# A change to a kernel

A Trainium2 kernel in raw Bass. Each change is traced through the code before it is run; then its result is given, and at the end why.

## The inputs

From the reference program:

~~~python
kernel_name = 'mk_metaformer_d1_conv_nhwc128_5a493d'
~~~

The reference program's inputs, by name, type and shape:

~~~text
x: float32 [1, 384, 384, 128]
L0_conv_mask: float32 [1, 384, 384]
L0_conv_norm_w: float32 [128]
L0_conv_norm_b: float32 [128]
L0_conv_W_left: float32 [128, 128]
L0_conv_W_right: float32 [128, 128]
L0_conv_W_left_gate: float32 [128, 128]
L0_conv_W_right_gate: float32 [128, 128]
L0_conv_W_out_gate: float32 [128, 128]
L0_conv_out_norm_w: float32 [128]
L0_conv_out_norm_b: float32 [128]
L0_conv_W_out: float32 [128, 128]
L0_ffn_gate_w: float32 [64, 128]
L0_ffn_gate_b: float32 [64]
L0_ffn_weight1: float32 [64, 129, 512]
L0_ffn_weight2: float32 [64, 513, 128]
~~~

## The kernel

This version passes the check below. Parts that the changes do not touch are left out, as marked.

~~~python
import concourse.bass as bass
from concourse import mybir
from contextlib import ExitStack
def metaformer_layer_kernel(
    nc: bass.Bass,
    x: bass.AP,
    mask: bass.AP,
    norm_w: bass.AP,
    norm_b: bass.AP,
    W_left: bass.AP,
    W_right: bass.AP,
    W_left_gate: bass.AP,
    W_right_gate: bass.AP,
    W_out_gate: bass.AP,
    out_norm_w: bass.AP,
    out_norm_b: bass.AP,
    W_out: bass.AP,
    gate_w: bass.AP,
    gate_b: bass.AP,
    weight1: bass.AP,
    weight2: bass.AP,
    out: bass.AP,
):
# ... lines 24 to 27 left out
    ALU = mybir.AluOpType
    ACT = mybir.ActivationFunctionType
    AX = mybir.AxisListType
    ds = bass.ds
    P = 128
    N = x.shape[1]
    D = x.shape[3]
    E = gate_w.shape[0]
    HF = weight1.shape[2]
    K = 8
    S = N * N
    NBLK = N // P
    TB = 8
    TU = TB // 2
    RB = N // TB
    NB = NBLK * RB
    CB = P // TB
    NCH = NB // CB
    EPS_C = 1e-6
    EPS = 1e-5
    HC = HF // P
    XG = 8
    EG = E // 2
# ... lines 51 to 55 left out
    with ctx:
        def sb(name, shape, dt):
            return ctx.enter_context(nc.sbuf_tensor(name, shape, dt))
        def pb(name, shape, dt):
            return ctx.enter_context(nc.psum_tensor(name, shape, dt))
        def sem(name):
            return ctx.enter_context(nc.semaphore(name))
        sides = nc.dram_tensor("sides", (2, NBLK, NBLK, P, D * P), bf16, kind="Internal").ap()
        arena = sb("arena", [P, 4 * D * P], bf16)
        stage = arena[:, :].rearrange("k (c s d i) -> k c s d i", c=2, s=2, d=D)
        right_res = arena[:, 0:2 * D * P].rearrange("k (t d j) -> k t d j", t=2, d=D)
        tri = arena[:, 2 * D * P:4 * D * P].rearrange("j (c i d) -> j c i d", c=2, i=P)
# ... lines 68 to 74 left out
        def piece(*shape):
            n = 1
            for v in shape:
                n *= v
            flat = work[:, at[0]:at[0] + n]
            at[0] += n
            names = "abc"[:len(shape)]
            return flat.rearrange(f"p ({' '.join(names)}) -> p {' '.join(names)}",
                                  **{k: v for k, v in zip(names, shape)})
        tout = piece(2, TB, D)
        xin = piece(2, TB, D)
        xh, xnt, on, gated, tt = (piece(2, TU * D) for _ in range(5))
# ... lines 87 to 103 left out
        bst = sb("bst", [P, 2 * TB, 6], fp32)
        tmp = sb("tmp", [P, 3, 2 * TB], fp32)
        sm = sb("sm", [P, 2, 2, TB], fp32)
        xst = sb("xst", [P, 2, 2, TB], fp32)
        sm2 = sb("sm2", [P, 2, 2 * TB], fp32)
# ... lines 109 to 116 left out
        def carve(shape, dt=fp32):
            n = 1
            for v in shape:
                n *= v
            at = used[0]
            used[0] += n
            flat = work[:, at:at + n]
            if dt != fp32:
                flat = flat.bitcast(dt)
            if len(shape) == 2:
                return flat.rearrange("p (a b) -> p a b", a=shape[0])
            return flat
# ... lines 129 to 148 left out
        V_PICKED, V_VAR, V_U, V_PT, V_OE, V_NEW = 16, 83, 84, 89, 96, 97
# ... lines 150 to 188 left out
        b_triout = sem("b_triout")
        b_bn = sem("b_bn")
        b_s1 = sem("b_s1")
        b_s2 = sem("b_s2")
        b_sm = sem("b_sm")
        b_arg = sem("b_arg")
        b_ost = sem("b_ost")
        b_ost1 = sem("b_ost1")
        b_on = sem("b_on")
        b_on1 = sem("b_on1")
        b_otp = sem("b_otp")
        b_onw = sem("b_onw")
        b_gated = sem("b_gated")
        b_y = sem("b_y")
        b_t = sem("b_t")
        b_rst = sem("b_rst")
# ... lines 205 to 238 left out
        def live(n):
            return not isinstance(n, int) or 0 <= n < NB
        def await_(eng, s, v):
            if not isinstance(v, int) or v > 0:
                eng.wait_ge(s, v)
        def pass_on(eng, s):
            eng.sem_inc(s, 1)
        def rows_of(b):
            return ds((b % RB) * TB, TB)
        def cols_of(b):
            return ds((b // RB) * P, P)
        block = ctx.enter_context(nc.Block())
        @block.sync
        def _(sp):
# ... lines 253 to 261 left out
            def load_x(b, slot):
                await_(sp, a_xh, 2 * (b - 4) + 2)
                sp.dma_start(x_slots[slot], x3[rows_of(b), cols_of(b), :].rearrange("i j d -> j i d")
                             ).then_inc(a_x[slot], 16)
            def load_xs(lo, hi):
                with sp.Fori(lo // 4, hi // 4) as q:
                    for slot in range(4):
                        load_x(4 * q + slot, slot)
# ... lines 270 to 272 left out
            def store_side(c, side, quarter, stored):
                n = D * P // 4
                sp.dma_start(sides[ds(side, 1), c // NBLK, c % NBLK, :, quarter * n:(quarter + 1) * n
                                   ].rearrange("s k n -> k (s n)"),
                             stage[:, (c + 1) % 2, ds(side, 1), quarter * D // 4:(quarter + 1) * D // 4, :
                                   ].rearrange("k s d i -> k (s d i)")).then_inc(stored, 16)
# ... lines 279 to 298 left out
            for quarter in range(4):
                store_side(NCH - 1, 1, quarter, a_last[1])
            def load_lr(eb, par, resident):
                c = eb // CB
                jb, ib = c // NBLK, c % NBLK
                at = (eb % CB) * TB * P
                await_(sp, b_tri, 2 * (eb - 2) + 2)
                sp.dma_start(lr[:, par, 0:3, :, :].rearrange("k q d i -> k q (d i)"),
                             sides[0, :, ds(ib, 1), :, ds(at, TB * P)].rearrange("t o k n -> k (t o) n")
                             ).then_inc(b_lr[par], 16)
                sp.dma_start(lr[:, par, 3, :, :].rearrange("k d i -> k (d i)"),
                             sides[1, 2, ds(jb, 1), :, ds(at, TB * P)].rearrange("o k n -> k (o n)")
                             ).then_inc(b_lr[par], 16)
                if resident:
                    sp.dma_start(right_res[:, :, ds((eb % CB) * TB, TB), :].rearrange("k t d j -> k t (d j)"),
                                 sides[1, 0:2, ds(jb, 1), :, ds(at, TB * P)].rearrange("t o k n -> k (t o) n")
                                 ).then_inc(b_res[par], 16)
            def load_x2(b, par):
                await_(sp, b_xh, 2 * (b - 2) + 2)
                pass_on(sp, s_sp)
                for h in range(2):
                    await_(sp, b_t, 2 * (b - 2) + h + 1)
                    pass_on(sp, s_sp)
                    sp.dma_start(xin[:, par, h * TU:(h + 1) * TU, :],
                                 x3[ds((b % RB) * TB + h * TU, TU), cols_of(b), :].rearrange("i j d -> j i d")
                                 ).then_inc(b_x[par][h], 16)
            def store_t(b, par):
                sp.wait_ge(b_t, 2 * b + 2)
                sp.dma_start(out3[rows_of(b), cols_of(b), :].rearrange("i j d -> j i d"), tout[:, par, :, :]
                             ).then_inc(b_store[par], 16)
            load_lr(0, 0, False)
            load_lr(1, 1, False)
            for quarter in range(4):
                store_side(NCH - 1, 0, quarter, a_last[0])
            load_x2(0, 0)
            load_x2(1, 1)
            with sp.Fori(1, CB // 2 + 1) as eb_2:
                for par in range(2):
                    load_lr(2 * eb_2 + par, par, False)
            sp.wait_ge(a_last[0], 64)
            sp.wait_ge(a_last[1], 64)
            LA = CB + 2
            for lo, hi, resident in [(0, 30, False), (30, 46, True), (46, 78, False), (78, 94, True),
                                     (94, NB - LA, False)]:
                with sp.Fori(lo // 2, hi // 2) as b_2:
                    b = 2 * b_2
                    for par in range(2):
                        load_lr(b + par + LA, par, resident)
                        load_x2(b + par + 2, par)
                        store_t(b + par, par)
            for b in range(NB - LA, NB - CB):
                load_x2(b + 2, b % 2)
                store_t(b, b % 2)
            def load_layer1(e, slot, s_load):
                sp.dma_start(experts[:, ds(slot, 1), 0, :].rearrange("d e h -> d (e h)"),
                             weight1[ds(e, 1), 0:D, :].rearrange("e d h -> d (e h)")).then_inc(s_load, 16)
            def load_layer2(e, slot, s_load):
                sp.dma_start(experts[:, ds(slot, 1), 1, :].rearrange("p e (c o) -> p (e c) o", c=HC),
                             weight2[ds(e, 1), 0:HF, :].rearrange("e (c h) o -> h (e c) o", c=HC)
                             ).then_inc(s_load, 16)
            sp.wait_ge(b_tri, 2 * NB)
            sp.wait_ge(b_on, NB - CB)
            sp.wait_ge(b_on1, NB - CB)
            def early_experts(q):
                for k in range(3):
                    load_layer1(3 * q + k, 3 * q + k, c_early)
                    load_layer2(3 * q + k, 3 * q + k, c_early)
            with sp.Fori(0, CB // 2 - 1) as q:
                early_experts(q)
                for par in range(2):
                    b = 2 * q + NB - CB + par
                    load_x2(b + 2, par)
                    store_t(b, par)
            early_experts(CB // 2 - 1)
            store_t(NB - 2, 0)
            store_t(NB - 1, 1)
            sp.wait_ge(b_on, NB)
            sp.wait_ge(b_on1, NB)
            with sp.Fori(0, XG) as e:
                load_layer1(3 * XG + e, 3 * XG + e, c_w3)
                load_layer2(3 * XG + e, 3 * XG + e, c_w3)
            sp.wait_ge(b_exp, NB)
            for par in range(2):
                sp.wait_ge(b_store[par], 16 * NB // 2)
# ... lines 383 to 388 left out
            for k in range(4):
                sp.wait_ge(c_l1, k + 1)
                with sp.Fori(0, XG) as e:
                    load_layer1(EG + k * XG + e, k * XG + e, c_w1[k])
            for k in range(4):
                sp.wait_ge(c_l2, k + 1)
                with sp.Fori(0, XG) as e:
                    load_layer2(EG + k * XG + e, k * XG + e, c_w2[k])
            sp.wait_ge(c_scatter, 64)
        @block.gpsimd
        def _(pool):
# ... lines 400 to 404 left out
            def norm_x(b, par, slot):
# ... lines 406 to 408 left out
                nc.gpsimd.tensor_scalar(xst[:, par, 1, :], sm[:, par, 1, :], (1.0 + EPS) / D, EPS * EPS_C,
                                        ALU.mult, ALU.add).then_inc(a_arg, 1)
                nc.gpsimd.tensor_scalar(xst[:, par, 0, :], sm[:, par, 0, :], -0.5, 0.0,
                                        ALU.mult, ALU.add)
# ... lines 413 to 417 left out
                for h in range(2):
                    await_(pool, a_tp, 2 * (b - 1) + h + 1)
                    pass_on(pool, s_pool)
                    for t in range(TU):
                        n = h * TU + t
                        last = nc.gpsimd.tensor_scalar(xh[:, h, t * D:(t + 1) * D], x_slots[slot][:, n, :],
                                                       xst[:, par, 0, n:n + 1], xst[:, par, 1, n:n + 1],
                                                       ALU.add, ALU.mult)
                    last.then_inc(a_xh, 1)
            pool.wait_ge(s_const, 1)
            for b in range(4):
                norm_x(b, b % 2, b)
            with pool.Fori(1, NB // 4) as q:
                for slot in range(4):
                    norm_x(4 * q + slot, slot % 2, slot)
            pool.wait_ge(a_keep, NB)
            def norm_x2(b, par, h):
# ... lines 435 to 438 left out
                if isinstance(b, int) and b == 0:
                    pool.wait_ge(a_tp, 2 * NB - 1 + h)
                else:
                    pool.wait_ge(b_xtp, 2 * (b - 1) + h + 1)
                pass_on(pool, s_pool)
                for t in range(TU):
                    n = h * TU + t
                    last = nc.gpsimd.tensor_scalar(xh[:, h, t * D:(t + 1) * D], xin[:, par, n, :],
                                                   xst[:, par, 0, n:n + 1], xst[:, par, 1, n:n + 1],
                                                   ALU.add, ALU.mult)
                last.then_inc(b_xh, 1)
            def batch_stats(b, par):
                pool.wait_ge(b_sm, b + 2)
                await_(pool, b_lgs, 2 * (b - 2))
                await_(pool, b_on, b)
                await_(pool, b_on1, b)
                pass_on(pool, s_pool)
                nc.gpsimd.tensor_scalar(st2[:, par, 1, :], sm2[:, 1, :], 1.0 / D, EPS, ALU.mult, ALU.add
                                        ).then_inc(b_arg, 1)
                nc.gpsimd.tensor_scalar(ost[:, par, 0, :], sm2[:, 0, TB:2 * TB], -0.5, 0.0, ALU.mult, ALU.add)
                pool.wait_ge(b_arg, b + 2)
                nc.gpsimd.tensor_tensor(tst[:, par, 1, :], tst[:, par, 1, :], mhalf[:, :], ALU.pow
                                        ).then_inc(b_rst, 1)
                nc.gpsimd.tensor_tensor(ost[:, par, 1, :], ost[:, par, 1, :], mhalf[:, :], ALU.pow
                                        ).then_inc(b_ost, 1)
                pool.wait_ge(b_ost, b + 2)
                nc.gpsimd.tensor_tensor(ost[:, par, 2, :], ost[:, par, 0, :], ost[:, par, 1, :], ALU.mult
                                        ).then_inc(b_ost1, 1)
            def step(b, par):
                if live(b + 1):
                    norm_x2(b + 1, 1 - par, 0)
                batch_stats(b, par)
                if live(b + 1):
                    norm_x2(b + 1, 1 - par, 1)
# ... lines 473 to 475 left out
            for b in range(4):
                step(b, b % 2)
            with pool.Fori(2, NB // 2 - 1) as b_2:
                step(2 * b_2, 0)
                step(2 * b_2 + 1, 1)
            for b in range(NB - 2, NB + 1):
                step(b, b % 2)
            pool.wait_ge(b_exp, NB)
            for par in range(2):
# ... lines 485 to 494 left out
            pool.wait_ge(c_v, V_VAR)
            nc.gpsimd.tensor_scalar(rst4[:, :], mv4[:, :, 1], 1.0, EPS, ALU.mult, ALU.add).then_inc(c_pool, 1)
            pool.wait_ge(c_pool, 1)
            nc.gpsimd.tensor_tensor(rst4[:, :], rst4[:, :], mhalf[:, 0:4], ALU.pow).then_inc(c_pool, 1)
# ... lines 499 to 512 left out
        def _(pe):
# ... lines 514 to 528 left out
            def transpose_x(u, h):
                pe.wait_ge(a_xh, u + 1)
                await_(pe, a_xn, u - 1)
                for t in range(TU):
                    last = nc.tensor.transpose(bank[h][:, t * P:(t + 1) * P], xh[:, h, t * D:(t + 1) * D],
                                               ident[:, :])
                last.then_inc(a_tp, 1)
            def project(u, h):
                pe.wait_ge(a_xn, u + 1)
                for t in range(TU):
                    await_(pe, a_side, 4 * (u - 1) + t + 1)
                    nc.tensor.matmul(bank[2 + t][:, :], xnt[:, h, t * P:(t + 1) * P], w_lr,
                                     start=True, stop=True).then_inc(a_lr, 1)
            pe.wait_ge(s_wcopy, 17)
            transpose_x(0, 0)
# ... lines 544 to 557 left out
            bxo = [bx, bo]
            def triangle(eb, par, h, resident):
                if h == 0:
                    pe.wait_ge(b_lr[par], 32 * (eb // 2) + 32)
                    if resident:
                        pe.wait_ge(b_res[par], (eb // (NBLK * CB) - 1) * (16 * CB // 2) + 16 * ((eb % CB) // 2) + 16)
                await_(pe, b_triout, 2 * eb + h)
                for q in range(TU):
                    dd = h * TU + q
                    d = (eb % CB) * TB + dd
                    o = be[:, q * P:(q + 1) * P]
                    for k in range(2):
                        nc.tensor.matmul(o, right_res[:, k, ds(d, 1), :].rearrange("k o j -> k (o j)"),
                                         lr[:, par, k, dd, :], start=(k == 0), stop=False)
                    last = nc.tensor.matmul(o, lr[:, par, 3, dd, :], lr[:, par, 2, dd, :], start=False, stop=True)
                last.then_inc(b_tri, 1)
            def transpose_x2(b, h):
                pe.wait_ge(b_xh, 2 * b + h + 1)
                if h == 0:
                    await_(pe, b_tt, 2 * (b - 1))
                else:
                    await_(pe, b_onw, 2 * b)
                for t in range(TU):
                    last = nc.tensor.transpose(bxo[h][:, t * P:(t + 1) * P], xh[:, h, t * D:(t + 1) * D],
                                               ident[:, :])
                last.then_inc(b_xtp, 1)
            def gate(b, h):
                pe.wait_ge(b_xn, 2 * b + h + 1)
                await_(pe, b_gated, 2 * (b - 1) + h + 1)
                nc.tensor.matmul(bg[h][:, :], w_og[:, :], xnt[:, h, :], start=True, stop=True).then_inc(b_gate, 1)
            def transpose_on(b, h):
                pe.wait_ge(b_on1 if h else b_on, b + 1)
                if h == 0:
                    pe.wait_ge(b_xn, 2 * b + 2)
                else:
                    pe.wait_ge(b_onw, 2 * b + 1)
                for t in range(TU):
                    last = nc.tensor.transpose(bo[:, t * P:(t + 1) * P], on[:, h, t * D:(t + 1) * D], ident[:, :])
                last.then_inc(b_otp, 1)
            def project_out(b, h):
                pe.wait_ge(b_gated, 2 * b + h + 1)
                await_(pe, b_t, 2 * b + h)
                for t in range(TU):
                    last = nc.tensor.matmul(by[:, t * D:(t + 1) * D], gated[:, h, t * P:(t + 1) * P], w_o[:, :],
                                            start=True, stop=True)
                last.then_inc(b_y, 1)
            def transpose_t(b, par, h):
                pe.wait_ge(b_t, 2 * b + h + 1)
                if h == 0:
                    pe.wait_ge(b_xn, 2 * NB if isinstance(b, int) and b == NB - 1 else 2 * b + 3)
                else:
                    pe.wait_ge(b_tt, 2 * b + 1)
                for t in range(TU):
                    last = nc.tensor.transpose(bx[:, t * P:(t + 1) * P], tout[:, par, h * TU + t, :], ident[:, :])
                last.then_inc(b_ttp, 1)
            def logits(b, h):
                pe.wait_ge(b_tt, 2 * b + h + 1)
                await_(pe, b_lgs, 2 * b + h)
                for t in range(TU):
                    at = (h * TU + t) * E
                    last = nc.tensor.matmul(bl[:, at:at + E], tt[:, h, t * P:(t + 1) * P], g_c[:, :],
                                            start=True, stop=True)
                last.then_inc(b_logit, 1)
            def transpose_logits(b):
                pe.wait_ge(b_lgs, 2 * b + 2)
                await_(pe, b_exp, b)
                for h in range(2):
                    for q in range(2):
                        at = (2 * h + q) * P
                        last = nc.tensor.transpose(blt[:, at:at + P], lgs[:, h, 2 * q * E:(2 * q + 2) * E],
                                                   ident[:, :])
                last.then_inc(b_ltp, 1)
            def step(b, par, tri=False, resident=False):
                if tri:
                    triangle(b + CB, par, 0, resident)
                if live(b):
                    transpose_x2(b, 1)
                if live(b - 2):
                    transpose_logits(b - 2)
                if live(b):
                    gate(b, 0)
                if live(b - 1):
                    transpose_t(b - 1, 1 - par, 0)
                if live(b):
                    transpose_on(b, 0)
                if tri:
                    triangle(b + CB, par, 1, resident)
                if live(b):
                    gate(b, 1)
                if live(b - 1):
                    transpose_t(b - 1, 1 - par, 1)
                if live(b):
                    transpose_on(b, 1)
                if live(b - 1):
                    logits(b - 1, 0)
                if live(b):
                    project_out(b, 0)
                if live(b - 1):
                    logits(b - 1, 1)
                if live(b + 1):
                    transpose_x2(b + 1, 0)
                if live(b):
                    project_out(b, 1)
            pe.wait_ge(a_side, 8 * NB)
            pe.wait_ge(b_resfirst, 64)
            for eb in range(2):
                for h in range(2):
                    triangle(eb, eb, h, False)
            with pe.Fori(1, CB // 2) as eb_2:
                for par in range(2):
                    for h in range(2):
                        triangle(2 * eb_2 + par, par, h, False)
            transpose_x2(0, 0)
            for b in range(4):
                step(b, b % 2, True)
            for lo, hi, tri_on, resident in [(4, 32, True, False), (32, 48, True, True), (48, 80, True, False),
                                             (80, 96, True, True), (96, 128, True, False),
                                             (128, NB - 2, False, False)]:
                with pe.Fori(lo // 2, hi // 2) as b_2:
                    for par in range(2):
                        step(2 * b_2 + par, par, tri_on, resident)
            for b in range(NB - 2, NB + 2):
                step(b, b % 2)
            pe.wait_ge(c_v, V_DIAG)
            pe.wait_ge(c_iota, 2)
            nc.tensor.matmul(bank[2][:, :], ones[0:E, 0:P], diag[0:E, :], start=True, stop=True).then_inc(c_row, 1)
            for s in range(4):
                pe.wait_ge(c_v, V_U + s)
# ... lines 686 to 688 left out
            for g in range(2):
                rows_g = slice(g * EG, (g + 1) * EG)
                for e in range(EG):
                    if e % XG == 0:
                        if g == 0:
                            pe.wait_ge(c_early, 3 * XG * 32)
                            if e == 3 * XG:
                                pe.wait_ge(c_w3, XG * 32)
                        else:
                            pe.wait_ge(c_w1[e // XG], XG * 16)
                    last = nc.tensor.matmul(bank[4][rows_g, :], pooled_d[:, g, e * EG:(e + 1) * EG],
# ... lines 700 to 723 left out
        def _(act):
            nw, nb_, ow, ob = (cols[:, n:n + 1] for n in range(4))
            def out_of_x(u, h):
                act.wait_ge(a_tp, u + 1)
                await_(act, a_lr, 4 * (u - 1))
                nc.scalar.activation(xnt[:, h, :], bank[h][:, :], ACT.Identity, bias=nb_, scale=nw
                                     ).then_inc(a_xn, 1)
            def sigmoids(u, h):
                for j in range(2):
                    for t in range(2):
                        act.wait_ge(a_lr, 4 * u + 2 * j + t + 1)
                        await_(act, a_side, 4 * (u - 1) + 2 * j + t + 1)
                        nc.scalar.activation(sig[:, j, t, :], bank[2 + 2 * j + t][:, 2 * D:4 * D], ACT.Sigmoid
                                             ).then_inc(a_sig, 1)
            act.wait_ge(s_wload, 16 * 14)
            act.wait_ge(s_wcopy, 17)
            out_of_x(0, 0)
            for b in range(2):
# ... lines 742 to 744 left out
                sigmoids(2 * b + 1, 1)
            with act.Fori(2, NB - 1, 1) as b:
                out_of_x(2 * b + 1, 1)
                sigmoids(2 * b, 0)
                out_of_x(2 * b + 2, 0)
                sigmoids(2 * b + 1, 1)
            out_of_x(2 * NB - 1, 1)
            sigmoids(2 * NB - 2, 0)
            sigmoids(2 * NB - 1, 1)
            bx, bg, be, bo, blt = bank[0], bank[1:3], bank[3], bank[4], bank[7]
            bxo = [bx, bo]
            def out_of_triangle(b, h, reused):
                eb = b + CB
                act.wait_ge(b_tri, 2 * eb + h + 1)
                if reused:
                    act.wait_ge(b_on, CB * (b // CB))
                nc.scalar.activation(
                    tri[:, ds((eb // CB + 1) % 2, 1), :, ds((eb % CB) * TB + h * TU, TU)].rearrange(
                        "j o i d -> j (o i) d"),
                    be[:, :].rearrange("j (d i) -> j i d", d=TU), ACT.Copy).then_inc(b_triout, 1)
            def norm_o1(b, par):
                act.wait_ge(b_ost1, b + 1)
                await_(act, b_otp, 2 * b)
                for t in range(TU):
                    n = TU + t
                    last = nc.scalar.activation(
                        on[:, 1, t * D:(t + 1) * D],
                        tri[:, ds((b // CB + 1) % 2, 1), ds((b % CB) * TB + n, 1), :].rearrange(
                            "j o i d -> j (o i d)"),
                        ACT.Identity, bias=ost[:, 1 - par, 2, n:n + 1], scale=ost[:, 1 - par, 1, n:n + 1])
                last.then_inc(b_on1, 1)
            def out_of_x2(b, h):
                act.wait_ge(b_xtp, 2 * b + h + 1)
                await_(act, b_gate, 2 * (b - 1) + h + 1)
                nc.scalar.activation(xnt[:, h, :], bxo[h][:, :], ACT.Identity, bias=nb_, scale=nw).then_inc(b_xn, 1)
            def gate_tanh(b, h):
                act.wait_ge(b_gate, 2 * b + h + 1)
                nc.scalar.activation(bg[h][:, :], bg[h][:, :], ACT.Tanh, scale=0.5).then_inc(b_tanh, 1)
            def out_of_on(b, h):
                act.wait_ge(b_otp, 2 * b + h + 1)
                await_(act, b_y, 2 * (b - 1) + h + 1)
                nc.scalar.activation(gated[:, h, :], bo[:, :], ACT.Identity, bias=ob, scale=ow).then_inc(b_onw, 1)
            def out_of_t(b, h):
                act.wait_ge(b_ttp, 2 * b + h + 1)
                await_(act, b_logit, 2 * (b - 1) + h + 1)
                nc.scalar.activation(tt[:, h, :], bx[:, :], ACT.Copy).then_inc(b_tt, 1)
            def exps(b):
                act.wait_ge(b_negm, b + 1)
                nc.scalar.activation(blt[:, :], blt[:, :], ACT.Exp, bias=negm[:, :],
                                     accum_out=csum[:, ds(b, 1)]).then_inc(b_exp, 1)
            def step(b, par, tri_on=False, reused=False):
                if live(b):
                    out_of_x2(b, 1)
                if tri_on:
                    out_of_triangle(b, 0, reused)
                if live(b):
                    gate_tanh(b, 0)
                if live(b - 1):
                    out_of_t(b - 1, 0)
                if live(b):
                    norm_o1(b, par)
                    out_of_on(b, 0)
                if tri_on:
                    out_of_triangle(b, 1, reused)
                if live(b):
                    gate_tanh(b, 1)
                if live(b - 1):
                    out_of_t(b - 1, 1)
                if live(b):
                    out_of_on(b, 1)
                if live(b - 2):
                    exps(b - 2)
                if live(b + 1):
                    out_of_x2(b + 1, 0)
            nc.scalar.activation(csum[:, 0:1], mhalf[:, 0:1], ACT.Exp)
            act.wait_ge(a_last[1], 64)
            with act.Fori(0, CB, 1) as eb0:
                for h in range(2):
                    act.wait_ge(b_tri, 2 * eb0 + h + 1)
                    nc.scalar.activation(tri[:, 1, :, ds(eb0 * TB + h * TU, TU)],
                                         be[:, :].rearrange("j (d i) -> j i d", d=TU), ACT.Copy
                                         ).then_inc(b_triout, 1)
            act.wait_ge(a_last[0], 64)
            out_of_x2(0, 0)
            for b in range(4):
                step(b, b % 2, True)
            for lo, hi, tri_on, reused in [(4, CB, True, False), (CB, NB - CB, True, True),
                                           (NB - CB, NB - 2, False, False)]:
                with act.Fori(lo // 2, hi // 2) as b_2:
                    for par in range(2):
                        step(2 * b_2 + par, par, tri_on, reused)
            for b in range(NB - 2, NB + 2):
                step(b, b % 2)
            act.wait_ge(c_v, V_TOP)
            nc.scalar.activation(wexp[:, :], cand[:, :, 0], ACT.Exp, bias=negtop[:, :]).then_inc(c_act, 1)
            act.wait_ge(c_v, V_M2)
            nc.scalar.activation(hm[0:E, :], both[0:E, :, 16], ACT.Exp, bias=neg2[0:E, :]).then_inc(c_act, 1)
            nc.scalar.activation(ev[0:E, :], v8[0:E, :], ACT.Exp, bias=neg2[0:E, :]).then_inc(c_act, 1)
            for g in range(2):
                act.wait_ge(c_hb, g + 1)
                nc.scalar.activation(hid[g * EG:(g + 1) * EG, :], hpre[g * EG:(g + 1) * EG, :], ACT.Gelu
                                     ).then_inc(c_gelu, 1)
        @block.vector
        def _(dve):
            dests = [w_lr[:, n * D:(n + 1) * D] for n in range(4)] + [w_og[:, :]]
            for n in range(15):
# ... lines 851 to 854 left out
                elif n == 5:
                    nc.vector.tensor_scalar(w_o[:, :], src, 0.5, None, ALU.mult).then_inc(s_wcopy, 1)
                else:
                    m = n - 6
                    nc.vector.tensor_copy(mask_t[:, m % NBLK, (m // NBLK) * P:(m // NBLK + 1) * P], src
                                          ).then_inc(s_wcopy, 1)
                if n == 5:
                    nc.vector.reduce_sum(negm[0:E, :], wraw[0:E, 6, :], axis=AX.X).then_inc(s_gmean, 1)
                    dve.wait_ge(s_gmean, 1)
                    nc.vector.tensor_scalar(tmp[0:E, 0, 0:1], negm[0:E, :], 1.0 / D, None, ALU.mult
                                            ).then_inc(s_gmean, 1)
                    dve.wait_ge(s_gmean, 2)
                    nc.vector.tensor_scalar(wraw[0:E, 7, :], wraw[0:E, 6, :], tmp[0:E, 0, 0:1], None,
                                            ALU.subtract).then_inc(s_gcen, 1)
            dve.wait_ge(s_wt, 16)
            nc.vector.tensor_copy(g_c[:, :], bank[1][:, 0:E]).then_inc(s_wcopy, 2)
            def moments(n, count, dst, s_1, s_2, s_out):
                nc.vector.tensor_tensor(tmp[:, 0, 0:n], bst[:, 0:n, 1], bst[:, 0:n, 4], ALU.subtract
                                        ).then_inc(s_1, 1)
                nc.vector.tensor_tensor(dst[:, 0, :], bst[:, 0:n, 1], bst[:, 0:n, 4], ALU.add)
                nc.vector.tensor_tensor(tmp[:, 1, 0:n], bst[:, 0:n, 2], bst[:, 0:n, 5], ALU.add)
                dve.wait_ge(s_1, count)
                nc.vector.scalar_tensor_tensor(tmp[:, 2, 0:n], tmp[:, 0, 0:n], D / 4.0, tmp[:, 0, 0:n],
                                               ALU.mult, ALU.mult).then_inc(s_2, 1)
                dve.wait_ge(s_2, count)
                nc.vector.tensor_tensor(dst[:, 1, :], tmp[:, 1, 0:n], tmp[:, 2, 0:n], ALU.add).then_inc(s_out, 1)
            def tile_stats(b, slot, t):
                if t == 0:
                    dve.wait_ge(a_x[slot], 16 * (b // 4) + 16)
                last = nc.vector.bn_stats(bst[:, t, :], x_slots[slot][:, t, :])
                if t == TB - 1:
                    last.then_inc(a_bn, 1)
            def end_stats(b, slot):
                await_(dve, a_pow, b - 1)
                dve.wait_ge(a_bn, b + 1)
                moments(TB, b + 1, sm[:, slot % 2, :, :], a_s1, a_s2, a_sm)
            def stage_sides(b, stored, stats_too=None):
                if stored:
                    dve.wait_ge(a_store, 8 * 16 * ((b - CB) // CB))
                c = b // CB
                for n in range(TB):
                    dve.wait_ge(a_sig, TB * b + n + 1)
                    i = (b % RB) * TB + n
                    il = (b % CB) * TB + n
                    nc.vector.scalar_tensor_tensor(
                        stage[:, ds((c + 1) % 2, 1), :, :, ds(il, 1)].rearrange("k o s d i -> k (o s) (d i)"),
                        bank[2 + n % 4][:, 0:2 * D].rearrange("k (s d) -> k s d", s=2),
                        mask_t[:, ds(b // RB, 1), ds(i, 1)].rearrange("k o i -> k (o i)"),
                        sig[:, (n // 2) % 2, n % 2, :].rearrange("k (s d) -> k s d", s=2),
                        ALU.mult, ALU.mult).then_inc(a_side, 1)
                    if stats_too is not None:
                        tile_stats(b + 3, stats_too, n)
                if stats_too is not None:
                    end_stats(b + 3, stats_too)
            dve.wait_ge(s_wcopy, 17)
            nc.vector.memset(bst[:, :, :], 0.0).then_inc(s_dve, 1)
            dve.wait_ge(s_dve, 1)
            for b in range(3):
# ... lines 913 to 915 left out
            for b in range(4):
                stage_sides(b, False, (b + 3) % 4)
            for lo, hi, stored in [(4, 2 * CB, False), (2 * CB, NB - 4, True)]:
                with dve.Fori(lo // 4, hi // 4) as q:
                    for k in range(4):
                        stage_sides(4 * q + k, stored, (k + 3) % 4)
            for b in range(NB - 4, NB):
                stage_sides(b, True, (b + 3) % 4 if b + 3 < NB else None)
            bg, by, bl, blt = bank[1:3], bank[5], bank[6], bank[7]
            def maxima(b):
                dve.wait_ge(b_ltp, b + 1)
                pass_on(dve, s_dve)
                nc.vector.max(m8[:, :], blt[:, :]).then_inc(b_m8, 1)
                dve.wait_ge(b_m8, b + 1)
                nc.vector.tensor_copy(cand[:, ds(b, 1), :], m8[:, :].rearrange("p (o k) -> p o k", o=1))
                nc.vector.max_index(i8[:, :], m8[:, :], blt[:, :]).then_inc(b_i8, 1)
                await_(dve, b_exp, b)
                nc.vector.tensor_scalar(negm[:, :], m8[:, 0:1], -1.0, None, ALU.mult).then_inc(b_negm, 1)
                dve.wait_ge(b_i8, b + 1)
                nc.vector.tensor_copy(cidx[:, ds(b, 1), :], i8[:, :].rearrange("p (o k) -> p o k", o=1)
                                      ).then_inc(b_keep, 1)
            def batch_stats(b, par):
                if live(b + 1):
                    dve.wait_ge(b_triout, 2 * CB * ((b + 1) // CB) + 2 * CB)
                    for t in range(TB):
                        last = nc.vector.bn_stats(bst[:, TB + t, :], tri_tile(b + 1, t))
                if live(b - 1):
                    dve.wait_ge(b_t, 2 * b)
                    for t in range(TB):
                        last = nc.vector.bn_stats(bst[:, t, :], tout[:, 1 - par, t, :])
                last.then_inc(b_bn, 1)
                dve.wait_ge(b_bn, b + 2)
                moments(2 * TB, b + 2, sm2, b_s1, b_s2, b_sm)
            def gates(b, h):
                dve.wait_ge(b_tanh, 2 * b + h + 1)
                dve.wait_ge(b_onw, 2 * b + h + 1)
                nc.vector.scalar_tensor_tensor(gated[:, h, :], bg[h][:, :], 1.0, gated[:, h, :], ALU.add, ALU.mult
                                               ).then_inc(b_gated, 1)
            def scale_logits(b, par, h):
                dve.wait_ge(b_logit, 2 * b + h + 1)
                dve.wait_ge(b_rst, b + 3)
                await_(dve, b_ltp, b)
                nc.vector.tensor_tensor(
                    lgs[:, h, :].rearrange("p (t e) -> p t e", t=TU),
                    bl[:, h * TU * E:(h + 1) * TU * E].rearrange("p (t e) -> p t e", t=TU),
                    tst[:, 1 - par, 1, h * TU:(h + 1) * TU].unsqueeze(2).broadcast_to([P, TU, E]), ALU.mult
                ).then_inc(b_lgs, 1)
            def residual(b, par, h):
                dve.wait_ge(b_y, 2 * b + h + 1)
                if h == 0:
                    await_(dve, b_store[par], 16 * (b // 2))
                await_(dve, b_ttp, 2 * (b - 2) + h + 1)
                nc.vector.tensor_tensor(tout[:, par, h * TU:(h + 1) * TU, :],
                                        by[:, :].rearrange("p (t d) -> p t d", t=TU),
                                        xin[:, par, h * TU:(h + 1) * TU, :], ALU.add).then_inc(b_t, 1)
            def tri_tile(b, t):
                return tri[:, ds((b // CB + 1) % 2, 1), ds((b % CB) * TB + t, 1), :].rearrange("j o i d -> j (o i d)")
            def norm_o(b, par):
                dve.wait_ge(b_ost, b + 1)
                await_(dve, b_otp, 2 * (b - 1) + 1)
                for t in range(TU):
                    last = nc.vector.tensor_scalar(on[:, 0, t * D:(t + 1) * D], tri_tile(b, t),
                                                   ost[:, 1 - par, 0, t:t + 1],
                                                   ost[:, 1 - par, 1, t:t + 1], ALU.add, ALU.mult)
                last.then_inc(b_on, 1)
            def step(b, par):
                if live(b - 1) or live(b + 1):
                    batch_stats(b, par)
                if live(b - 2):
                    maxima(b - 2)
                if live(b):
                    gates(b, 0)
                if live(b - 1):
                    scale_logits(b - 1, 1 - par, 0)
                if live(b):
                    gates(b, 1)
                    residual(b, par, 0)
                if live(b - 1):
                    scale_logits(b - 1, 1 - par, 1)
                if live(b + 1):
                    norm_o(b + 1, 1 - par)
                if live(b):
                    residual(b, par, 1)
            batch_stats(-1, 1)
            norm_o(0, 0)
            for b in range(4):
                step(b, b % 2)
            with dve.Fori(2, NB // 2 - 1) as b_2:
                step(2 * b_2, 0)
                step(2 * b_2 + 1, 1)
            for b in range(NB - 2, NB + 2):
                step(b, b % 2)
            count = [0]
            def done(ins):
                count[0] += 1
                ins.then_inc(c_v, 1)
                dve.wait_ge(c_v, count[0])
            def mark(value):
                assert count[0] == value, (count[0], value)
# ... lines 1015 to 1136 left out
_INS = ['x', 'L0_conv_mask', 'L0_conv_norm_w', 'L0_conv_norm_b', 'L0_conv_W_left', 'L0_conv_W_right',
# ... lines 1138 to 1140 left out
def kernel(**inputs):
# ... lines 1142 to 1147 left out
    for name in _INS:
        a = _np.ascontiguousarray(inputs[name])
        arrays[f"in_{name}_dram"] = a
        args.append(nc.dram_tensor(f"in_{name}_dram", a.shape, _mybir.dt.from_np(a.dtype), kind="ExternalInput").ap())
    shape = inputs["x"].shape
    args.append(nc.dram_tensor("out_0_dram", shape, _mybir.dt.float32, kind="ExternalOutput").ap())
# ... lines 1154 to 1157 left out
~~~

## The check

Each version is built for the chip and then run in the instruction-level simulator with its race detector on. The run must end, and the outputs must be finite and agree with the reference within bounds. A version can fail by a data race, a semaphore race, a deadlock, NaN or inf, wrong values, a read of memory that it has not written, or a refusal by the build. The simulator fills memory that was never written with NaN and refuses most reads of bytes that still belong to an earlier tile.

## Change 1, to the kernel above

~~~diff
--- before.py
+++ after.py
@@ -195,6 +195,7 @@
         b_ost = sem("b_ost")
         b_ost1 = sem("b_ost1")
         b_on = sem("b_on")
+        b_on0 = sem("b_on0")
         b_on1 = sem("b_on1")
         b_otp = sem("b_otp")
         b_onw = sem("b_onw")
@@ -335,17 +336,20 @@
             with sp.Fori(1, CB // 2 + 1) as eb_2:
                 for par in range(2):
                     load_lr(2 * eb_2 + par, par, False)
+            load_lr(CB + 2, 0, False)
             sp.wait_ge(a_last[0], 64)
             sp.wait_ge(a_last[1], 64)
-            LA = CB + 2
-            for lo, hi, resident in [(0, 30, False), (30, 46, True), (46, 78, False), (78, 94, True),
-                                     (94, NB - LA, False)]:
-                with sp.Fori(lo // 2, hi // 2) as b_2:
-                    b = 2 * b_2
-                    for par in range(2):
-                        load_lr(b + par + LA, par, resident)
-                        load_x2(b + par + 2, par)
-                        store_t(b + par, par)
+            LA = CB + 3
+            def step(b, par, resident):
+                load_lr(b + LA, 1 - par, resident)
+                load_x2(b + 2, par)
+                store_t(b, par)
+            step(0, 0, False)
+            for lo, hi, resident in [(1, 29, False), (29, 45, True), (45, 77, False), (77, 93, True),
+                                     (93, NB - LA, False)]:
+                with sp.Fori((lo - 1) // 2, (hi - 1) // 2) as b_2:
+                    for k in range(2):
+                        step(2 * b_2 + 1 + k, 1 - k, resident)
             for b in range(NB - LA, NB - CB):
                 load_x2(b + 2, b % 2)
                 store_t(b, b % 2)
@@ -358,6 +362,7 @@
                              ).then_inc(s_load, 16)
             sp.wait_ge(b_tri, 2 * NB)
             sp.wait_ge(b_on, NB - CB)
+            sp.wait_ge(b_on0, NB - CB)
             sp.wait_ge(b_on1, NB - CB)
             def early_experts(q):
                 for k in range(3):
@@ -373,6 +378,7 @@
             store_t(NB - 2, 0)
             store_t(NB - 1, 1)
             sp.wait_ge(b_on, NB)
+            sp.wait_ge(b_on0, NB)
             sp.wait_ge(b_on1, NB)
             with sp.Fori(0, XG) as e:
                 load_layer1(3 * XG + e, 3 * XG + e, c_w3)
@@ -451,6 +457,7 @@
                 pool.wait_ge(b_sm, b + 2)
                 await_(pool, b_lgs, 2 * (b - 2))
                 await_(pool, b_on, b)
+                await_(pool, b_on0, b)
                 await_(pool, b_on1, b)
                 pass_on(pool, s_pool)
                 nc.gpsimd.tensor_scalar(st2[:, par, 1, :], sm2[:, 1, :], 1.0 / D, EPS, ALU.mult, ALU.add
@@ -588,6 +595,8 @@
             def transpose_on(b, h):
                 pe.wait_ge(b_on1 if h else b_on, b + 1)
                 if h == 0:
+                    pe.wait_ge(b_on0, b + 1)
+                if h == 0:
                     pe.wait_ge(b_xn, 2 * b + 2)
                 else:
                     pe.wait_ge(b_onw, 2 * b + 1)
@@ -629,7 +638,7 @@
                 last.then_inc(b_ltp, 1)
             def step(b, par, tri=False, resident=False):
                 if tri:
-                    triangle(b + CB, par, 0, resident)
+                    triangle(b + CB + 1, 1 - par, 0, resident)
                 if live(b):
                     transpose_x2(b, 1)
                 if live(b - 2):
@@ -640,12 +649,11 @@
                     transpose_t(b - 1, 1 - par, 0)
                 if live(b):
                     transpose_on(b, 0)
-                if tri:
-                    triangle(b + CB, par, 1, resident)
-                if live(b):
                     gate(b, 1)
                 if live(b - 1):
                     transpose_t(b - 1, 1 - par, 1)
+                if tri:
+                    triangle(b + CB + 1, 1 - par, 1, resident)
                 if live(b):
                     transpose_on(b, 1)
                 if live(b - 1):
@@ -667,16 +675,18 @@
                 for par in range(2):
                     for h in range(2):
                         triangle(2 * eb_2 + par, par, h, False)
+            for h in range(2):
+                triangle(CB, 0, h, False)
             transpose_x2(0, 0)
-            for b in range(4):
+            for b in range(3):
                 step(b, b % 2, True)
-            for lo, hi, tri_on, resident in [(4, 32, True, False), (32, 48, True, True), (48, 80, True, False),
-                                             (80, 96, True, True), (96, 128, True, False),
-                                             (128, NB - 2, False, False)]:
-                with pe.Fori(lo // 2, hi // 2) as b_2:
-                    for par in range(2):
-                        step(2 * b_2 + par, par, tri_on, resident)
-            for b in range(NB - 2, NB + 2):
+            for lo, hi, tri_on, resident in [(3, 31, True, False), (31, 47, True, True), (47, 79, True, False),
+                                             (79, 95, True, True), (95, NB - CB - 1, True, False),
+                                             (NB - CB - 1, NB - 1, False, False)]:
+                with pe.Fori((lo - 1) // 2, (hi - 1) // 2) as b_2:
+                    for k in range(2):
+                        step(2 * b_2 + 1 + k, 1 - k, tri_on, resident)
+            for b in range(NB - 1, NB + 2):
                 step(b, b % 2)
             pe.wait_ge(c_v, V_DIAG)
             pe.wait_ge(c_iota, 2)
@@ -753,26 +763,26 @@
             sigmoids(2 * NB - 1, 1)
             bx, bg, be, bo, blt = bank[0], bank[1:3], bank[3], bank[4], bank[7]
             bxo = [bx, bo]
-            def out_of_triangle(b, h, reused):
-                eb = b + CB
+            def out_of_triangle(eb, h, reused):
                 act.wait_ge(b_tri, 2 * eb + h + 1)
                 if reused:
-                    act.wait_ge(b_on, CB * (b // CB))
+                    act.wait_ge(b_on, CB * ((eb - CB) // CB))
                 nc.scalar.activation(
                     tri[:, ds((eb // CB + 1) % 2, 1), :, ds((eb % CB) * TB + h * TU, TU)].rearrange(
                         "j o i d -> j (o i) d"),
                     be[:, :].rearrange("j (d i) -> j i d", d=TU), ACT.Copy).then_inc(b_triout, 1)
-            def norm_o1(b, par):
-                act.wait_ge(b_ost1, b + 1)
-                await_(act, b_otp, 2 * b)
-                for t in range(TU):
-                    n = TU + t
+            def norm_o1(b, par, h):
+                if h == 0:
+                    act.wait_ge(b_ost1, b + 1)
+                await_(act, b_otp, 2 * (b - 1) + h + 1)
+                for t in range(TU) if h else range(2, TU):
+                    n = h * TU + t
                     last = nc.scalar.activation(
-                        on[:, 1, t * D:(t + 1) * D],
+                        on[:, h, t * D:(t + 1) * D],
                         tri[:, ds((b // CB + 1) % 2, 1), ds((b % CB) * TB + n, 1), :].rearrange(
                             "j o i d -> j (o i d)"),
                         ACT.Identity, bias=ost[:, 1 - par, 2, n:n + 1], scale=ost[:, 1 - par, 1, n:n + 1])
-                last.then_inc(b_on1, 1)
+                last.then_inc(b_on1 if h else b_on0, 1)
             def out_of_x2(b, h):
                 act.wait_ge(b_xtp, 2 * b + h + 1)
                 await_(act, b_gate, 2 * (b - 1) + h + 1)
@@ -795,27 +805,27 @@
             def step(b, par, tri_on=False, reused=False):
                 if live(b):
                     out_of_x2(b, 1)
-                if tri_on:
-                    out_of_triangle(b, 0, reused)
-                if live(b):
                     gate_tanh(b, 0)
                 if live(b - 1):
                     out_of_t(b - 1, 0)
                 if live(b):
-                    norm_o1(b, par)
+                    norm_o1(b, par, 1)
+                if tri_on:
+                    out_of_triangle(b + CB + 1, 0, reused)
+                if live(b):
                     out_of_on(b, 0)
-                if tri_on:
-                    out_of_triangle(b, 1, reused)
-                if live(b):
                     gate_tanh(b, 1)
                 if live(b - 1):
                     out_of_t(b - 1, 1)
+                if tri_on:
+                    out_of_triangle(b + CB + 1, 1, reused)
                 if live(b):
                     out_of_on(b, 1)
                 if live(b - 2):
                     exps(b - 2)
                 if live(b + 1):
                     out_of_x2(b + 1, 0)
+                    norm_o1(b + 1, 1 - par, 0)
             nc.scalar.activation(csum[:, 0:1], mhalf[:, 0:1], ACT.Exp)
             act.wait_ge(a_last[1], 64)
             with act.Fori(0, CB, 1) as eb0:
@@ -825,15 +835,18 @@
                                          be[:, :].rearrange("j (d i) -> j i d", d=TU), ACT.Copy
                                          ).then_inc(b_triout, 1)
             act.wait_ge(a_last[0], 64)
+            for h in range(2):
+                out_of_triangle(CB, h, False)
             out_of_x2(0, 0)
-            for b in range(4):
+            norm_o1(0, 0, 0)
+            for b in range(3):
                 step(b, b % 2, True)
-            for lo, hi, tri_on, reused in [(4, CB, True, False), (CB, NB - CB, True, True),
-                                           (NB - CB, NB - 2, False, False)]:
-                with act.Fori(lo // 2, hi // 2) as b_2:
-                    for par in range(2):
-                        step(2 * b_2 + par, par, tri_on, reused)
-            for b in range(NB - 2, NB + 2):
+            for lo, hi, tri_on, reused in [(3, CB - 1, True, False), (CB - 1, NB - CB - 1, True, True),
+                                           (NB - CB - 1, NB - 1, False, False)]:
+                with act.Fori((lo - 1) // 2, (hi - 1) // 2) as b_2:
+                    for k in range(2):
+                        step(2 * b_2 + 1 + k, 1 - k, tri_on, reused)
+            for b in range(NB - 1, NB + 2):
                 step(b, b % 2)
             act.wait_ge(c_v, V_TOP)
             nc.scalar.activation(wexp[:, :], cand[:, :, 0], ACT.Exp, bias=negtop[:, :]).then_inc(c_act, 1)
@@ -922,15 +935,18 @@
             for b in range(NB - 4, NB):
                 stage_sides(b, True, (b + 3) % 4 if b + 3 < NB else None)
             bg, by, bl, blt = bank[1:3], bank[5], bank[6], bank[7]
-            def maxima(b):
+            def take_maxima(b):
                 dve.wait_ge(b_ltp, b + 1)
                 pass_on(dve, s_dve)
                 nc.vector.max(m8[:, :], blt[:, :]).then_inc(b_m8, 1)
+            def keep_maxima(b):
                 dve.wait_ge(b_m8, b + 1)
                 nc.vector.tensor_copy(cand[:, ds(b, 1), :], m8[:, :].rearrange("p (o k) -> p o k", o=1))
+            def find_maxima(b):
                 nc.vector.max_index(i8[:, :], m8[:, :], blt[:, :]).then_inc(b_i8, 1)
                 await_(dve, b_exp, b)
                 nc.vector.tensor_scalar(negm[:, :], m8[:, 0:1], -1.0, None, ALU.mult).then_inc(b_negm, 1)
+            def keep_index(b):
                 dve.wait_ge(b_i8, b + 1)
                 nc.vector.tensor_copy(cidx[:, ds(b, 1), :], i8[:, :].rearrange("p (o k) -> p o k", o=1)
                                       ).then_inc(b_keep, 1)
@@ -944,8 +960,19 @@
                     for t in range(TB):
                         last = nc.vector.bn_stats(bst[:, t, :], tout[:, 1 - par, t, :])
                 last.then_inc(b_bn, 1)
+                if live(b - 2):
+                    take_maxima(b - 2)
                 dve.wait_ge(b_bn, b + 2)
-                moments(2 * TB, b + 2, sm2, b_s1, b_s2, b_sm)
+                nc.vector.tensor_tensor(tmp[:, 0, :], bst[:, :, 1], bst[:, :, 4], ALU.subtract).then_inc(b_s1, 1)
+                nc.vector.tensor_tensor(sm2[:, 0, :], bst[:, :, 1], bst[:, :, 4], ALU.add)
+                nc.vector.tensor_tensor(tmp[:, 1, :], bst[:, :, 2], bst[:, :, 5], ALU.add)
+                dve.wait_ge(b_s1, b + 2)
+                nc.vector.scalar_tensor_tensor(tmp[:, 2, :], tmp[:, 0, :], D / 4.0, tmp[:, 0, :],
+                                               ALU.mult, ALU.mult).then_inc(b_s2, 1)
+                if live(b - 2):
+                    keep_maxima(b - 2)
+                dve.wait_ge(b_s2, b + 2)
+                nc.vector.tensor_tensor(sm2[:, 1, :], tmp[:, 1, :], tmp[:, 2, :], ALU.add).then_inc(b_sm, 1)
             def gates(b, h):
                 dve.wait_ge(b_tanh, 2 * b + h + 1)
                 dve.wait_ge(b_onw, 2 * b + h + 1)
@@ -973,7 +1000,7 @@
             def norm_o(b, par):
                 dve.wait_ge(b_ost, b + 1)
                 await_(dve, b_otp, 2 * (b - 1) + 1)
-                for t in range(TU):
+                for t in range(2):
                     last = nc.vector.tensor_scalar(on[:, 0, t * D:(t + 1) * D], tri_tile(b, t),
                                                    ost[:, 1 - par, 0, t:t + 1],
                                                    ost[:, 1 - par, 1, t:t + 1], ALU.add, ALU.mult)
@@ -981,10 +1008,15 @@
             def step(b, par):
                 if live(b - 1) or live(b + 1):
                     batch_stats(b, par)
+                elif live(b - 2):
+                    take_maxima(b - 2)
+                    keep_maxima(b - 2)
                 if live(b - 2):
-                    maxima(b - 2)
+                    find_maxima(b - 2)
                 if live(b):
                     gates(b, 0)
+                if live(b - 2):
+                    keep_index(b - 2)
                 if live(b - 1):
                     scale_logits(b - 1, 1 - par, 0)
                 if live(b):
~~~

### Trace

1. Hunks in order.
- New semaphore `b_on0`.
- SP: one more `load_lr(CB + 2, 0, False)`; `LA = CB + 3`; `lr` slot `1 - par`; loops start at odd b.
- SP: `b_on0` waits before the expert loads. Pool `batch_stats`: `await_(pool, b_on0, b)`.
- PE: `transpose_on(b, 0)` also waits `b_on0`; `triangle` takes `b + CB + 1`, half 1 issued later; prologue `triangle(CB, 0, h)`; new bounds.
- ACT: `out_of_triangle` takes `eb`; `norm_o1` gains `h`, writes `on[:, 0]` tiles 2..3 for h = 0, and waits `b_ost1` only for h = 0; step reordered; prologue extended.
- DVE: `maxima` split in four, `moments` inlined, `norm_o` writes tiles 0..1.

2. Constants. `CB = 16`, `TU = 4`. The old PE range `(128, NB - 2)` has no triangle and ACT uses `NB - CB` there, so NB = 144, N = 384, `RB = 48`.

3. SP bounds. `LA = 19`, `NB - LA = 125`. Step 0 loads eb 19 in slot 1; `Fori(0, 14)` gives b 1..28 with par = b % 2, so `1 - par` is the parity of b + 19. Resident b 29..44 is eb 48..63 and 77..92 is eb 96..111, as before. The last loop covers b 93..124, ending at eb 143; the tail `range(125, 128)` continues. Prologue loads eb 0..18. Every eb is loaded once.

4. PE and ACT bounds. PE: b 0..2 static, loops 3..126 with triangles (eb 20..143), resident 31..46 (eb 48..63) and 79..94 (eb 96..111). Static steps give eb 17..19, the prologue eb 16. The loop 127..142 has dynamic b, where `live` is always true: b + 1 ≤ 143 and b − 2 ≥ 1 are valid. `transpose_t(b - 1)` for b − 1 = 143 falls in the static step 144, so its `isinstance` case holds. Waits at b = 3 are positive, e.g. `await_(pe, b_exp, 1)`. ACT `reused` starts at b = 15, eb 32, the first second use of `tri[:, 1]`.

5. Does the extra prologue load hang? `load_lr(18)` waits `b_tri ≥ 34`, triangle 16 finished. That needs `b_lr[0] ≥ 288` (already issued) and `b_triout ≥ 33`, which ACT gives after `a_last[0]`, whose stores were issued earlier on SP. No cycle. `tri[:, 0]` overlaps `stage[:, 1, 0]`, and `act.wait_ge(a_last[0], 64)` precedes the write for eb 16.

6. Resident load against older readers. `load_lr(48)` waits `b_tri ≥ 94` (triangle 46 done) and writes `right_res` rows d 0..7, last read by eb 32. Closed by that wait; the `b_res` counts depend on eb only.

7. SP steady state. Step b waits on triangle b + 17 (PE step b), then `store_t(b)` needs `b_t ≥ 2b + 2`. PE step b needs `lr` for eb b + 17, loaded in SP step b − 2, after `store_t(b - 3)`. All backward in time.

8. Does the statistics of a new chunk wait on the right triangle? DVE `batch_stats(b)` waits `b_triout ≥ 32 * ((b + 1) // 16) + 32`. For b = 15: 64, eb 31 complete, now in ACT step 14, one step earlier. It needs only PE `triangle(31, 1)` in PE step 14. Free of cycles.

9. Reuse of `tri`. ACT step 15 writes eb 32 into `tri[:, 1]`, the buffer of b 0..15. It waits `b_on ≥ 16`: DVE `norm_o(15)`, issued in DVE step 14 after `bn_stats` on `tri_tile(15)`. Cycle? `norm_o(15)` needs `b_ost ≥ 16` (Pool stats 14) and `b_otp ≥ 29` (PE `transpose_on(14, 0)`), both from step 14. No cycle.

10. The ACT readers of that buffer. `norm_o1(15, par, 1)` reads `tri[:, 1, i = 124..127, :]`, all d. The next ACT instruction is `out_of_triangle(32, 0)`, writing `tri[:, 1, :, 0:4]`, all i. The bytes overlap: a write after read on one engine. Its waits are `b_tri ≥ 65` and `b_on ≥ 16`. `triangle(32, 0)` opens PE step 15, before `transpose_on(15, 1)`, so it does not carry `b_on1 ≥ 16`; `b_on` comes from DVE step 14, also earlier. In the old code eb 32 was written in step 16, after PE had passed `transpose_on(15, 1)` with its wait `b_on1 ≥ 16`, so `b_tri ≥ 65` implied completion of those reads. That chain is gone.

11. Is queue order enough? The Trainium skill's page "PSUM — Partial Sum Buffer" calls the ScalarE queue strict FIFO, which is start order; its page "ScalarE: Activation LUTs" says back-to-back ACTIVATEs overlap by about 93 ns. The last read is i = 127, d from 0; the write runs i = 0 upward, so element order favours the read, but no semaphore orders the pair. The kernel shows two habits: `moments` rewrites `tmp` and `maxima` rewrites `m8` only behind waits, with `pass_on` placed there, and `out_of_on` writes `gated` after a `b_y` wait. Each same-engine overwrite checked is covered by a semaphore chain; this one is not. The h = 0 reads, `norm_o1(15, 0)` at the end of step 14, are likewise uncovered for the write of half 0: PE waits `b_on0 ≥ 16` only in `transpose_on(15, 0)`, after `triangle(32, 0)`. For half 1, `b_tri ≥ 66` follows that wait but precedes `transpose_on(15, 1)`, so the h = 1 reads stay unordered there too.

12. `ost` for `norm_o1`. h = 0 waits `b_ost1 ≥ b + 1`; h = 1 follows on the same engine, so the wait holds. Pool stats b overwrites `ost[:, par]`, read for b − 1, after `b_on`, `b_on0`, `b_on1 ≥ b`. Cycle? `norm_o1(b + 1, 0)` ends ACT step b and needs Pool stats b, which needs `b_on0 ≥ b` (step b − 2) and `b_sm ≥ b + 2`. Backward.

13. `on` overwrite. h = 0 waits `b_otp ≥ 2(b − 1) + 1`, h = 1 waits `2b`: the earlier transposes. DVE tiles 0..1 and ACT tiles 2..3 are disjoint; PE waits on both semaphores.

14. DVE split. `take_maxima(b - 2)` waits `b_ltp ≥ b − 1`, early in PE step b. Before it PE needs `b_triout ≥ 2(b + 17)` (ACT step b − 1), `b_xh` for `(b, 1)` (Pool step b − 1), `b_lgs` (DVE step b − 1), `b_exp ≥ b − 2`. None needs `b_sm` of step b. `m8` overwrite is covered by `b_ltp` through `b_exp` and `b_negm`; `find_maxima` follows the `b_m8` wait. `i8` is rewritten a step after `keep_index`, whose completion chains through later `b_lgs`. Step 145 takes the `elif`. PE `triangle(…, 1)` waits `b_triout`, which ACT gives before `out_of_on(b, 0)`, after `out_of_t(b − 1, 0)`; those PE producers come earlier. The start of `norm_x2` is left out.

15. Weighing. Bounds, counts and waits give no deadlock and no wrong index. The one open pair is the read of `tri[:, 1]` by `norm_o1(15, …)` against the write by `out_of_triangle(32, …)` on ScalarE, repeated at each chunk edge, with the former semaphore chain removed. A data race report at b = 15 is expected; a pass needs same-engine queue order to count for write after read.

Verdict before the run: it fails with a data race (chance of passing: 42 in 100).

### Result

The version failed with a data race.

~~~text
RaceCondition: Single-core race (core 0)
WRITE(arena) without proper synchronization with prior op READ(arena) which is Activation instruction #1728, but this WRITE is only synchronized with Activation instructions through #1727.
Prior Instruction I-8068 : ACT Activation out=[dt.float32@work_set+6400:[[12032, 128], [1, 128]]] in=[dt.bfloat16@arena_set:R[Activation_tmp_8066][[65536, 128], [1, 128]], dt.float32@st2_set+42:[[96, 128], [1, 1]], dt.float32@st2_set+26:[[96, 128], [1, 1]], 0] func=ActivationFunctionType.Identity 
Current Instruction I-8210 : ACT Activation out=[dt.bfloat16@arena_set:R[Activation_tmp_8208][[65536, 128], [128, 128], [1, 4]]] in=[dt.float32@bank3_set:[[512, 128], [1, 128], [128, 4]], 0, 1, 0] func=ActivationFunctionType.Copy  update:S[b_triout]++1
~~~

## Trying a fix

Steps 10 and 11 found this: READ #1728 is likely `norm_o1(15, 1, 0)`, tile 2, and the WRITE to `arena` is `out_of_triangle(32, ...)`, synchronized only through #1727. The repair must make the write wait for both halves' reads; `b_on1`, incremented after them on the same engine, covers both.

~~~diff
--- before.py
+++ after.py
@@ -768,4 +768,5 @@
                 if reused:
                     act.wait_ge(b_on, CB * ((eb - CB) // CB))
+                    act.wait_ge(b_on1, CB * ((eb - CB) // CB))
                 nc.scalar.activation(
                     tri[:, ds((eb // CB + 1) % 2, 1), :, ds((eb % CB) * TB + h * TU, TU)].rearrange(
~~~

At eb 32 the wait asks for `b_on1` at 16, which `norm_o1(15, par, 1)` gives just before it in ScalarE order, after the h = 0 reads. Nothing later is needed, so no cycle arises. Later chunk edges repeat the count by 16, and later increments follow the first such wait. The remaining risk is a second race among the reordered instructions or the split maxima; the chains traced there hold, so a pass is likely. Chance of passing: 86 in 100.

The patched version passed the check.

The run confirms that the `b_on1` wait closes the reported race and that no second fault stops the check; the patched version was not run on a chip. The patch cures the fault. It gives up only the overlap on ScalarE between the last reads of a half of `tri` and its first overwrite at a chunk edge. The look-ahead and the split stay. The tile named in the try rests on the left-out view of `ost`. The output offset 6400 agrees with `on[:, 0]`, tile 2, if the left-out start of the pieces of `work` is 0.

## Why change 1 failed

The rule comes from the message: between two ScalarE activations like these, the write must be synchronized with the earlier read of the same bytes, even on one engine. Before the change, eb = 32 came in step 16, behind PE's `b_on1` wait in `transpose_on(15, 1)`, which protected the h = 1 reads. VectorE then read all the h = 0 tiles in `norm_o`, and the `b_on` wait covered them. Harm on a chip is unclear.

The trace in hindsight. Steps 10 and 11 decided it: they found the lost chain through `b_on1` and listed the h = 0 reads, likely the reported ones, as uncovered too. Two claims in step 11 are false. The first is "`moments` rewrites `tmp` and `maxima` rewrites `m8` only behind waits, with `pass_on` placed there". Of the two, only `maxima` has a `pass_on`. The second is that the h = 1 reads stay unordered for half 1. `triangle(32, 1)` waits for `b_triout` at 65, which `out_of_triangle(32, 0)` gives after those reads in ScalarE order, and the write of half 1 waits for `b_tri` at 66. So the open write at this edge is that of half 0. The result settles the doubt of step 15: the checker does not accept ScalarE queue order for a write after read. Step 5 took the `tri`/`stage` overlap from printed views; step 14 depended partly on the left-out start of `norm_x2`. The trace named no second fault, and the patched version showed none.

To carry over. When a change moves the refill of a double buffer one step earlier, list every reader of the half being overwritten, including readers on the writer's own engine. Check that a semaphore wait that implies the last read's completion, direct or through another engine, or, for a reader on the writer's own engine, an explicit drain, still comes before the overwrite.
